# Second layer-norm's scale refinement moved from GPSIMD to VectorE, with the GNN phase's ScalarE and VectorE work reordered around it

A Trainium2 kernel in raw Bass, reviewed for correctness before it was run.

## The reference

~~~python
import numpy as np
import jax
import jax.numpy as jnp
def _softmax(x, axis=-1):
    return jax.nn.softmax(x, axis=axis)
def _gelu(x):
    return jax.nn.gelu(x, approximate=True)
def _silu(x):
    return jax.nn.silu(x)
def _sigmoid(x):
    return jax.nn.sigmoid(x)
def _layernorm(x, axis=-1, eps=1e-05):
    m = jnp.mean(x, axis=axis, keepdims=True)
    v = jnp.var(x, axis=axis, keepdims=True)
    return (x - m) / jnp.sqrt(v + eps)
def _scatter_add(tgt, idx, src, axis=0):
    return tgt.at[idx].add(src)
def _segment_sum(src, seg, n):
    return jax.ops.segment_sum(src, seg, n)
kernel_name = 'mk_adj_ffn_d1_adj_r2_6966b3'
def setup_inputs(seed: int=0):
    np.random.seed(seed)
    _w = jnp.asarray
    def _rec_inputs():
        import jax
        import jax.numpy as jnp
        _gk = jax.random.key(seed)
        x = -0.0003929 + 0.9999 * jax.random.normal(jax.random.fold_in(_gk, 1), (32, 256, 256), jnp.float32)
        _a = jax.random.bernoulli(jax.random.fold_in(_gk, 2), 0.0078125, (32, 256, 256))
        _a = jnp.logical_or(_a, jnp.swapaxes(_a, -1, -2))
        _a = jnp.logical_or(_a, jnp.eye(256, dtype=bool))
        _af = _a.astype(jnp.float32)
        _af = _af * jax.random.uniform(jax.random.fold_in(_gk, 3), (32, 256, 256), jnp.float32, 0.05, 1)
        adj = _af
        return (x, adj)
    x, adj = _rec_inputs()
    def _L0_gnn_setup():
        import jax, jax.numpy as jnp
        import numpy as np
        B, N, F_IN, F_HID, F_OUT = (32, 512, 256, 256, 256)
        def _gcn_layer(x, adj, W, b):
            support = jnp.einsum('bnf,fh->bnh', x, W)
            return jnp.einsum('bnm,bmh->bnh', adj, support) + b
        key = jax.random.key(seed)
        ks = jax.random.split(key, 8)
        def xavier(k, fan_in, fan_out):
            bound = float(np.sqrt(6.0 / (fan_in + fan_out)))
            return jax.random.uniform(k, (fan_in, fan_out), jnp.float32, -bound, bound)
        return {'batch_graph': jax.random.normal(ks[0], (B, N, F_IN), jnp.float32), 'adj': jax.random.uniform(ks[1], (B, N, N), jnp.float32), 'W1': xavier(ks[2], F_IN, F_HID), 'b1': jnp.zeros((F_HID,), jnp.float32), 'W2': xavier(ks[3], F_HID, F_HID), 'b2': jnp.zeros((F_HID,), jnp.float32), 'W3': xavier(ks[4], F_HID, F_OUT), 'b3': jnp.zeros((F_OUT,), jnp.float32)}
    _L0_gnn_all = _L0_gnn_setup()
    _L0_gnn_in = {k: v for k, v in _L0_gnn_all.items() if k in ('W1', 'b1', 'W2', 'b2', 'W3', 'b3')}
    del _L0_gnn_all
    def _L0_ffn_setup():
        import jax, jax.numpy as jnp
        import numpy as np
        D_MODEL = 256
        D_FF = 1024
        N_EXPERTS = 64
        K_ACTIVE = 2
        N_HASHES = 4
        LAYER_ID = 0
        SALT = 0.0
        BUCKET_SCALE = 8.0
        CAPACITY_FACTOR = 1.25
        key = jax.random.key(seed)
        k0, k1, k2, k3 = jax.random.split(key, 4)
        B, S = (4, 1024)
        hidden_states = jax.random.normal(k0, (B, S, D_MODEL), dtype=jnp.float32)
        W_hash = jax.random.normal(k1, (N_HASHES, D_MODEL), dtype=jnp.float32) / np.float32(np.sqrt(D_MODEL))
        W1 = jax.random.normal(k2, (N_EXPERTS, D_MODEL, D_FF), dtype=jnp.float32) * np.float32(1.0 / np.sqrt(D_MODEL))
        b1 = jnp.zeros((N_EXPERTS, D_FF), dtype=jnp.float32)
        W2 = jax.random.normal(k3, (N_EXPERTS, D_FF, D_MODEL), dtype=jnp.float32) * np.float32(1.0 / np.sqrt(D_FF))
        b2 = jnp.zeros((N_EXPERTS, D_MODEL), dtype=jnp.float32)
        return {'hidden_states': hidden_states, 'W_hash': W_hash, 'W1': W1, 'b1': b1, 'W2': W2, 'b2': b2}
    _L0_ffn_all = _L0_ffn_setup()
    _L0_ffn_in = {k: v for k, v in _L0_ffn_all.items() if k in ('W_hash', 'W1', 'b1', 'W2', 'b2')}
    del _L0_ffn_all
    return {'x': x, 'adj': adj, 'L0_gnn_W1': _L0_gnn_in['W1'], 'L0_gnn_b1': _L0_gnn_in['b1'], 'L0_gnn_W2': _L0_gnn_in['W2'], 'L0_gnn_b2': _L0_gnn_in['b2'], 'L0_gnn_W3': _L0_gnn_in['W3'], 'L0_gnn_b3': _L0_gnn_in['b3'], 'L0_ffn_W_hash': _L0_ffn_in['W_hash'], 'L0_ffn_W1': _L0_ffn_in['W1'], 'L0_ffn_b1': _L0_ffn_in['b1'], 'L0_ffn_W2': _L0_ffn_in['W2'], 'L0_ffn_b2': _L0_ffn_in['b2']}
def reference(x, adj, L0_gnn_W1, L0_gnn_b1, L0_gnn_W2, L0_gnn_b2, L0_gnn_W3, L0_gnn_b3, L0_ffn_W_hash, L0_ffn_W1, L0_ffn_b1, L0_ffn_W2, L0_ffn_b2):
    import jax
    import jax.numpy as jnp
    def _L0_gnn_ref(batch_graph, adj, W1, b1, W2, b2, W3, b3):
        import jax, jax.numpy as jnp
        import numpy as np
        B, N, F_IN, F_HID, F_OUT = (32, 512, 256, 256, 256)
        def _gcn_layer(x, adj, W, b):
            support = jnp.einsum('bnf,fh->bnh', x, W)
            return jnp.einsum('bnm,bmh->bnh', adj, support) + b
        x = jax.nn.relu(_gcn_layer(batch_graph, adj, W1, b1))
        x = jax.nn.relu(_gcn_layer(x, adj, W2, b2))
        out = _gcn_layer(x, adj, W3, b3)
        return out
    def _L0_ffn_ref(hidden_states, W_hash, W1, b1, W2, b2):
        import jax, jax.numpy as jnp
        import numpy as np
        D_MODEL = 256
        D_FF = 1024
        N_EXPERTS = 64
        K_ACTIVE = 2
        N_HASHES = 4
        LAYER_ID = 0
        SALT = 0.0
        BUCKET_SCALE = 8.0
        CAPACITY_FACTOR = 1.25
        B, S, D = hidden_states.shape
        T = B * S
        x = hidden_states.reshape(T, D)
        scores = x @ W_hash.T
        buckets = jnp.mod(jnp.floor(scores * BUCKET_SCALE + SALT).astype(jnp.int32) + LAYER_ID, N_EXPERTS)
        selected = buckets[:, :K_ACTIVE]
        flat_e = selected.reshape(-1)
        C = int(np.ceil(T * K_ACTIVE / N_EXPERTS * CAPACITY_FACTOR))
        oh = jax.nn.one_hot(flat_e, N_EXPERTS, dtype=jnp.int32)
        pos = jnp.sum((jnp.cumsum(oh, axis=0) - 1) * oh, axis=1)
        valid = pos < C
        pos_c = jnp.clip(pos, 0, C - 1)
        x_rep = jnp.repeat(x, K_ACTIVE, axis=0)
        buf = jnp.zeros((N_EXPERTS, C, D), dtype=x.dtype).at[flat_e, pos_c].add(jnp.where(valid[:, None], x_rep, 0.0))
        h = jax.nn.gelu(jnp.einsum('ecd,edf->ecf', buf, W1) + b1[:, None, :], approximate=False)
        y = jnp.einsum('ecf,efd->ecd', h, W2) + b2[:, None, :]
        out_pairs = jnp.where(valid[:, None], y[flat_e, pos_c], 0.0)
        out = out_pairs.reshape(T, K_ACTIVE, D).mean(axis=1)
        return out.reshape(B, S, D)
    x = x + _L0_gnn_ref(_layernorm(x, axis=-1), adj, L0_gnn_W1, L0_gnn_b1, L0_gnn_W2, L0_gnn_b2, L0_gnn_W3, L0_gnn_b3)
    x = x + _L0_ffn_ref(_layernorm(x, axis=-1), L0_ffn_W_hash, L0_ffn_W1, L0_ffn_b1, L0_ffn_W2, L0_ffn_b2)
    return x
_drawn_inputs = setup_inputs
def setup_inputs(seed=0):
    import zlib
    import numpy as np
    out = dict(_drawn_inputs(seed))
    spreads = {'L0_gnn_b1': (0.0, 0.1),
     'L0_gnn_b2': (0.0, 0.1),
     'L0_gnn_b3': (0.0, 0.1),
     'L0_ffn_b1': (0.0, 0.8),
     'L0_ffn_b2': (0.0, 0.761)}
    factors = {}
    for name, (base, spread) in spreads.items():
        noise = np.random.default_rng([zlib.crc32(name.encode()), seed]).standard_normal(out[name].shape)
        drawn = base * np.exp(spread * noise) if base else spread * noise
        out[name] = jnp.asarray(drawn.astype(out[name].dtype))
    for name, factor in factors.items():
        out[name] = (out[name] * factor).astype(out[name].dtype)
    return out
~~~

## The kernel before

This version passed the check below.

Parts that the change does not touch are left out, as marked.

~~~python
import concourse.bass as bass
from concourse import mybir
from contextlib import ExitStack
def gnn_then_hash_routed_experts(
    nc: bass.Bass,
    x: bass.AP,
    adj: bass.AP,
    gw1: bass.AP,
    gb1: bass.AP,
    gw2: bass.AP,
    gb2: bass.AP,
    gw3: bass.AP,
    gb3: bass.AP,
    w_hash: bass.AP,
    ew1: bass.AP,
    eb1: bass.AP,
    ew2: bass.AP,
    eb2: bass.AP,
    out: bass.AP,
):
    fp32 = mybir.dt.float32
    fp32r = mybir.dt.float32r
    bf16 = mybir.dt.bfloat16
    i32 = mybir.dt.int32
    ALU = mybir.AluOpType
    ACT = mybir.ActivationFunctionType
    AX = mybir.AxisListType
    P = 128
    B, N, D = x.shape
    E, _, F = ew1.shape
    K = 2
    T = B * N
    CAP = -(-(T * K * 5) // (E * 4))
    EPS = 1e-5
    BUCKET_SCALE = 8.0
    PAIRS = B // 2
    TPP = 2 * N // P
    KD = D // P
    NT = T // P
    JF = F // P
    WIDTHS = [128, 192, 256, CAP]
    PLAIN = 192
    HIDDEN_RING = 4
    FILL = P
    STRIDE = CAP + FILL
    CB = -(-CAP // P)
    SPARE = CB * P
    ROW = D + 4
    ID, WEIGHT = D, D + 1
    DROPPED = float(1 << 20)
    U = 4
    HALF = E // 2
    SENT = 16 * CB
    def blocks(w):
        return [(c, min(P, w - c * P)) for c in range(-(-w // P))]
    rows_hbm = nc.dram_tensor("expert_rows", (E * STRIDE, ROW), fp32, kind="Internal").ap()
# ... lines 57 to 59 left out
    with ctx:
        def sb(name, shape, dt=fp32):
            return ctx.enter_context(nc.sbuf_tensor(name, shape, dt))
        def sem(name):
            return ctx.enter_context(nc.semaphore(name))
# ... lines 65 to 69 left out
        with ExitStack() as first:
            def sb1(name, shape, dt=fp32):
                return first.enter_context(nc.sbuf_tensor(name, shape, dt))
# ... lines 73 to 103 left out
            stats = sb1("stats", [P, TPP, 6])
            mv = sb1("mv", [P, 2, TPP, 2])
            var_e = sb1("var_e", [P, 2, TPP])
            rstd = sb1("rstd", [P, 2, 4, TPP])
            shift = sb1("shift", [P, TPP])
            payload = sb1("payload", [P, K, TPP, ROW])
            prod = sb1("prod", [P, K * TPP, D])
# ... lines 111 to 143 left out
        ps = ctx.enter_context(nc.psum_tensor("ps", [P, 8, 512], fp32))
        T_BANK, Y_BANK, H1_BANK, S2_BANK, H2_BANK, S3_BANK, O3_BANK = 0, 1, 2, 3, 0, 1, 2
        PREFIX = ps[:, 3, 0:TPP * E]
        COUNTS = ps[:, 7, 0:E]
        XT_BANKS, H_BANK, H_BANKS, Y_BANK2 = ps[:, 0:2, :], 2, 4, 6
        def bank(b, g):
            return ps[:, 4 * g + b, :].rearrange("p (k n) -> p k n", k=2)
        def y_bank(c, m):
            return ps[0:m, Y_BANK2 + c // 2, (c % 2) * D:(c % 2) * D + D]
        S = {n: sem(n) for n in """
            adj_loaded x_loaded consts_in eb1_loaded consts_made
            adj_t_ps y_ps h1_ps s2_ps h2_ps s3_ps o3_ps
            gw1_hi gw1_lo adj_hi adj_lo y_lo s2_lo s3_lo adj_t_sb y_sb h1_sb s2_sb h2_sb s3_sb x1_made
            xn_made xb3_made scale_step shift_step scale_made scale2_made var_made newton_step cnt_made prefix_ps prefix_read run_made
            slots_made rows_made rows_copied x1_stored spare_zeroed rows_known y_bias total_ps count_made b1_ps b1_sb dve_step pool_step
            xt_ps xt_sb hid_ps gelu_done hid_hi hid_lo down_done xt_hi w1_hi w1_lo w2_hi y_made passed""".split()}
        rows_sent = [sem(f"rows_sent{k}") for k in range(K)]
        y_sent = [sem(f"y_sent{u}") for u in range(U)]
        filled = [sem(f"filled{u}") for u in range(U)]
        xr_loaded = [sem(f"xr_loaded{u}") for u in range(U)]
        w1_loaded = [sem(f"w1_loaded{u}") for u in range(U)]
        w2_loaded = [sem(f"w2_loaded{h}") for h in range(2)]
        w2_lo = [sem(f"w2_lo{h}") for h in range(2)]
        b2_loaded = [sem(f"b2_loaded{s}") for s in range(2)]
        N_CONSTS = 8
        block = ctx.enter_context(nc.Block())
        def expert(j, u):
            return 2 * j + u // 2 + HALF * (u % 2)
        def later(j, u, d):
            return j + (u + d) // U, (u + d) % U
        def uses(j, u):
            return 2 * j + u // 2 + 1
        def rounds_sent(eng, j, u, d):
            at, place = later(j, u, d)
            eng.wait_ge(y_sent[place], SENT * (at + 1))
        def counts_of(eng, which, j, ahead):
            n = U + (0 if is_last(j, E // U) else ahead)
            return nc.values_load_multi_w_load_instructions(
                count[0:1, bass.ds(U * j, n)], engines=(which,), min_val=0, max_val=CAP)[1]
        def by_width(eng, n, body):
            with eng.If(n < WIDTHS[0] + 1):
# ... lines 185 to 198 left out
        def pairs(eng, body):
            body(0)
            with eng.Fori(1, PAIRS - 1) as i:
                body(i)
            body(PAIRS - 1)
        def passed(eng):
            eng.sem_inc(S["passed"], 1)
        def is_first(i):
            return isinstance(i, int) and i == 0
        def is_last(i, n):
            return isinstance(i, int) and i == n - 1
        @block.sync
        def _(sp):
# ... lines 212 to 217 left out
            def store_x1(i):
                sp.wait_ge(S["x1_made"], 2 * i + 2)
                sp.dma_start(out[bass.ds(i * 2 * N, 2 * N), :].rearrange("(t p) d -> p t d", p=P),
                             x1[:, :, :]).then_inc(S["x1_stored"], 16)
            def load_w1(j, u):
                sp.dma_start(w1_sb[:, u, :, :], ew1[expert(j, u)].rearrange(
# ... lines 224 to 250 left out
            with sp.Fori(1, PAIRS) as i:
                sp.wait_ge(S["adj_t_ps"], 2 * i)
                load_adj(i)
                sp.wait_ge(S["xn_made"], 2 * i)
                sp.wait_ge(S["xb3_made"], i)
                load_x(i)
                store_x1(i - 1)
# ... lines 258 to 261 left out
            def load_rows(j, u, n):
# ... lines 263 to 265 left out
                def body(w):
                    full, rest = w // P, w % P
                    if full:
                        sp.dma_start(xr[:, u, 0:full, :], rows_hbm[bass.ds(row, full * P), :].rearrange(
                            "(c p) d -> p c d", p=P)).then_inc(xr_loaded[u], 16 if rest else 32)
                    if rest:
                        sp.dma_start(xr[0:rest, u, full, :], rows_hbm[bass.ds(
                            row + full * P, rest), :]).then_inc(xr_loaded[u], 16 if full else 32)
                by_width(sp, n, body)
            sp.wait_ge(S["count_made"], 1)
# ... lines 276 to 307 left out
            for u in range(U):
                sp.wait_ge(y_sent[u], SENT * (E // U))
        @block.gpsimd
        def _(pool):
            nc.gpsimd.memset(xr[:, :, :, :], 0.0)
            nc.gpsimd.memset(ones_f[:, :], 1.0)
            nc.gpsimd.memset(ones_b[:, :], 1.0)
            nc.gpsimd.memset(run_cnt[:, :], 0.0)
            nc.gpsimd.memset(minus_half[:, :], -0.5)
            nc.gpsimd.memset(payload[:, :, :, :], 1.0 / K)
            nc.gpsimd.memset(empty_row[:, :], 0.0).then_inc(S["pool_step"], 1)
            pool.wait_ge(S["pool_step"], 1)
            nc.gpsimd.memset(empty_row[:, ID:ID + 1], float(T))
            nc.gpsimd.affine_select(out=ident[:, :], in_=ones_f[:, :], compare_op=ALU.is_equal, fill=0.0, base=0,
                                    pattern=[[-1, P]], channel_multiplier=1)
            nc.gpsimd.affine_select(out=before[:, :], in_=ones_b[:, :], compare_op=ALU.is_gt, fill=0.0, base=0,
                                    pattern=[[1, P]], channel_multiplier=-1)
            nc.gpsimd.iota(expert_no[:, :], pattern=[[1, E]], base=0, channel_multiplier=0,
                           allow_small_or_imprecise_dtypes=True)
            nc.gpsimd.iota(spare_no[:, :], pattern=[[P, CB]], base=0, channel_multiplier=1,
                           allow_small_or_imprecise_dtypes=True)
            nc.gpsimd.iota(token_no[:, :, :], pattern=[[TPP * P, PAIRS], [P, TPP]], base=0, channel_multiplier=1,
                           allow_small_or_imprecise_dtypes=True).then_inc(S["consts_made"], 1)
            pool.wait_ge(S["consts_in"], 16 * N_CONSTS)
            def add_b3(i):
                pool.wait_ge(S["x_loaded"], 16 * (i + 1))
                if not is_first(i):
                    pool.wait_ge(S["x1_made"], 2 * i)
                nc.gpsimd.tensor_tensor(xb3[:, :, :], x_in[:, :, :],
                                        gb3_bc[:, :].unsqueeze(1).to_broadcast([P, TPP, D]),
                                        ALU.add).then_inc(S["xb3_made"], 1)
            def count_pair(i):
                pool.wait_ge(S["prefix_ps"], i + 1)
                nc.gpsimd.tensor_tensor(two_cnt[:, :, :], tile_cnt[:, 0:2, :], tile_cnt[:, 2:4, :],
                                        ALU.add).then_inc(S["pool_step"], 1)
                pool.wait_ge(S["pool_step"], 2 * i + 2)
                nc.gpsimd.tensor_tensor(run_cnt[:, :], run_cnt[:, :], two_cnt[:, 0, :], ALU.add).then_inc(S["pool_step"], 1)
                pool.wait_ge(S["pool_step"], 2 * i + 3)
                nc.gpsimd.tensor_tensor(run_cnt[:, :], run_cnt[:, :], two_cnt[:, 1, :], ALU.add).then_inc(S["run_made"], 1)
                pool.wait_ge(S["run_made"], i + 1)
            def send_rows(i, k):
                if k == 1:
                    pool.wait_ge(S["rows_copied"], i + 1)
                pool.wait_ge(S["slots_made"], i + 1)
                passed(pool)
                for t in range(TPP):
                    c = k * TPP + t
                    nc.gpsimd.indirect_dma_start(
                        out=rows_hbm, out_offset=bass.IndirectOffsetOnAxis(ap=slot[:, c:c + 1], axis=0),
                        in_=payload[:, k, t, :], in_offset=None, bounds_check=E * STRIDE - 1,
                        oob_is_err=False).then_inc(rows_sent[k], 16)
            def scales(which, n):
                r = rstd[:, which, :, :]
                at = 4 * (n - 1)
                def step(ins, k):
                    ins.then_inc(S["newton_step"], 1)
                    pool.wait_ge(S["newton_step"], at + k)
                pool.wait_ge(S["var_made"], n)
                step(nc.gpsimd.tensor_tensor(r[:, 0, :], var_e[:, which, :], minus_half[:, :], ALU.pow), 1)
                step(nc.gpsimd.tensor_tensor(r[:, 1, :], r[:, 0, :], r[:, 0, :], ALU.mult), 2)
                step(nc.gpsimd.tensor_tensor(r[:, 2, :], r[:, 1, :], var_e[:, which, :], ALU.mult), 3)
                passed(pool)
                step(nc.gpsimd.tensor_scalar(r[:, 1, :], r[:, 2, :], -0.5, 1.5, ALU.mult, ALU.add), 4)
                return nc.gpsimd.tensor_tensor(r[:, 3, :], r[:, 0, :], r[:, 1, :], ALU.mult)
            def first_scales(i, n):
                scales(0, n).then_inc(S["scale_step"], 1)
                pool.wait_ge(S["scale_step"], i + 1)
                nc.gpsimd.tensor_tensor(shift[:, :], mv[:, 0, :, 0], rstd[:, 0, 3, :],
                                        ALU.mult).then_inc(S["shift_step"], 1)
                pool.wait_ge(S["shift_step"], i + 1)
                passed(pool)
                nc.gpsimd.tensor_scalar(shift[:, :], shift[:, :], -1.0, None, ALU.mult).then_inc(S["scale_made"], 1)
            def second_scales(n):
                scales(1, n).then_inc(S["scale2_made"], 1)
            first_scales(0, 1)
            def adjacency_lo(i):
                for g in range(2):
                    pool.wait_ge(S["adj_hi"], 2 * i + g + 1)
                    nc.gpsimd.tensor_tensor(adj_lo[:, g, :, :], adj_t[:, g, :, :], adj_hi[:, g, :, :].bitcast(fp32),
                                            ALU.subtract).then_inc(S["adj_lo"], 1)
            def pair_of_graphs(i):
                if not is_first(i):
                    second_scales(2 * i + 1)
                add_b3(i)
                adjacency_lo(i)
                if not is_first(i) and not (isinstance(i, int) and i == 1):
                    send_rows(i - 2, 1)
                if not is_last(i, PAIRS):
                    first_scales(i + 1, 2 * i + 2)
                if not is_first(i):
                    count_pair(i - 1)
                    send_rows(i - 1, 0)
            for i in range(2):
                pair_of_graphs(i)
            with pool.Fori(2, PAIRS - 1) as i:
                pair_of_graphs(i)
            pair_of_graphs(PAIRS - 1)
            second_scales(2 * PAIRS)
            send_rows(PAIRS - 2, 1)
            def w1_lo_parts(j, u):
                for q in range(4):
                    pool.wait_ge(S["w1_hi"], 2 * (U * j + u) + q // 2 + 1)
                    cols = slice(q * F // 4, (q + 1) * F // 4)
                    nc.gpsimd.tensor_tensor(w1_lo[:, u % 2, :, cols], w1_sb[:, u, :, cols],
                                            w1_hi[:, u % 2, :, cols].bitcast(fp32), ALU.subtract).then_inc(S["w1_lo"], 1)
            def w2_lo_half(j, u):
                pool.wait_ge(S["w2_hi"], 2 * (U * j + u) + 2)
                nc.gpsimd.tensor_tensor(w2_low[:, u % 2, JF // 2:, :], w2_half[:, 1, :, :],
                                        w2_hi[:, u % 2, JF // 2:, :].bitcast(fp32), ALU.subtract).then_inc(w2_lo[1], 1)
            w1_lo_parts(0, 0)
            w2_lo_half(0, 0)
            count_pair(PAIRS - 1)
            for k in range(K):
                send_rows(PAIRS - 1, k)
            pool.wait_ge(S["x1_stored"], 16 * PAIRS)
            pool.wait_ge(S["spare_zeroed"], 16)
            pool.wait_ge(S["count_made"], 1)
            passed(pool)
            def send_results(j, u, n):
                def body(w):
# ... lines 428 to 432 left out
                    for c, m in cs:
                        nc.gpsimd.indirect_dma_start(
                            out=out, out_offset=bass.IndirectOffsetOnAxis(ap=row_i[0:m, u, c:c + 1], axis=0),
                            in_=y_out[0:m, u % 2, c, :], in_offset=None, bounds_check=T + SPARE - 1,
                            compute_op=ALU.add).then_inc(y_sent[u], SENT - 16 * (len(cs) - 1) if c == 0 else 16)
                by_width(pool, n, body)
            def w1_lo_where_split(j, u, n):
# ... lines 440 to 448 left out
            def round_of_sends(j):
                n = first_counts if is_first(j) else counts_of(pool, mybir.EngineType.Pool, j, 2)
                for u in range(U):
                    if not (is_last(j, E // U) and u == 3):
                        w2_lo_half(*later(j, u, 1))
                    if not (is_last(j, E // U) and u >= 2):
                        w1_lo_where_split(*later(j, u, 2), n[u + 2])
                    send_results(j, u, n[u])
            rounds(pool, round_of_sends)
        @block.scalar
        def _(act):
            act.wait_ge(S["consts_in"], 16 * N_CONSTS)
            def out_of_psum(to, frm, ready, done, g_no):
                act.wait_ge(ready, g_no + 1)
                nc.scalar.copy(to, frm).then_inc(done, 1)
            def relu_out(to, g, b, bias, ready, done, g_no):
                act.wait_ge(ready, g_no + 1)
                for hb in range(KD):
                    last = nc.scalar.activation(to[:, g, hb, :], bank(b, g)[:, hb, :], ACT.Relu,
                                                bias=bias[:, hb:hb + 1])
                last.then_inc(done, 1)
            nc.scalar.copy(gw1_hi[:, :, :], gw1_sb[:, :, :]).then_inc(S["gw1_hi"], 1)
            act.wait_ge(S["b1_ps"], 1)
            nc.scalar.copy(eb1_t[:, :, :].rearrange("p f e -> p (f e)"), ps[:, 3, :]).then_inc(S["b1_sb"], 1)
            def normalise(i, ts):
                if ts[0] == 0:
                    act.wait_ge(S["scale_made"], i + 1)
                for t in ts:
                    last = nc.scalar.activation(xn[:, t, :], x_in[:, t, :], ACT.Identity,
                                                scale=rstd[:, 0, 3, t:t + 1], bias=shift[:, t:t + 1])
                last.then_inc(S["xn_made"], 1)
            normalise(0, (0, 1))
            normalise(0, (2, 3))
            def copy_rows(i):
                act.wait_ge(S["rows_made"], i + 1)
                if not is_first(i):
                    act.wait_ge(rows_sent[1], 16 * TPP * i)
                nc.scalar.copy(payload[:, 1, :, 0:D], payload[:, 0, :, 0:D]).then_inc(S["rows_copied"], 1)
            def adjacencies_out(i):
                for g in range(2):
                    out_of_psum(adj_t[:, g, :, :], bank(T_BANK, g), S["adj_t_ps"], S["adj_t_sb"], 2 * i + g)
            adjacencies_out(0)
            def pair_of_graphs(i):
                for g in range(2):
                    if not is_first(i):
                        act.wait_ge(S["o3_ps"], 2 * (i - 1) + g + 1)
                    out_of_psum(adj_hi[:, g, :, :], bank(T_BANK, g), S["adj_t_ps"], S["adj_hi"], 2 * i + g)
                for g in range(2):
                    out_of_psum(y_hi[:, g, :, :], bank(Y_BANK, g), S["y_ps"], S["y_sb"], 2 * i + g)
                for g in range(2):
                    relu_out(h1_t, g, H1_BANK, gb1_sb, S["h1_ps"], S["h1_sb"], 2 * i + g)
                for g in range(2):
                    out_of_psum(s2_hi[:, g, :, :], bank(S2_BANK, g), S["s2_ps"], S["s2_sb"], 2 * i + g)
                for g in range(2):
                    relu_out(h2_t, g, H2_BANK, gb2_sb, S["h2_ps"], S["h2_sb"], 2 * i + g)
                if not is_first(i):
                    copy_rows(i - 1)
                for g in range(2):
                    out_of_psum(s3_hi[:, g, :, :], bank(S3_BANK, g), S["s3_ps"], S["s3_sb"], 2 * i + g)
                    if not is_last(i, PAIRS):
                        normalise(i + 1, (2 * g, 2 * g + 1))
                if not is_last(i, PAIRS):
                    adjacencies_out(i + 1)
            pairs(act, pair_of_graphs)
            def w2_hi_parts(j, u):
                i = U * j + u
                if not (is_first(j) and u < 2):
                    act.wait_ge(S["down_done"], i - 1)
                for h in range(2):
                    act.wait_ge(w2_loaded[h], 16 * (i + 1))
                    nc.scalar.copy(w2_hi[:, u % 2, h * JF // 2:(h + 1) * JF // 2, :],
                                   w2_half[:, h, :, :]).then_inc(S["w2_hi"], 1)
            act.wait_ge(w1_loaded[0], 16)
            for h in range(2):
                cols = slice(h * F // 2, (h + 1) * F // 2)
                nc.scalar.copy(w1_hi[:, 0, :, cols], w1_sb[:, 0, :, cols]).then_inc(S["w1_hi"], 1)
            w2_hi_parts(0, 0)
            copy_rows(PAIRS - 1)
            act.wait_ge(S["count_made"], 1)
            act.wait_ge(S["b1_sb"], 1)
            passed(act)
            def round_of_gelus(j):
                n = counts_of(act, mybir.EngineType.Activation, j, 0)
                for u in range(U):
                    i = U * j + u
                    bias = bass.ds(expert(j, u), 1)
                    def body(w):
# ... lines 536 to 548 left out
                        if not (is_first(j) and u == 0):
                            act.wait_ge(S["y_made"], i)
                        for c, m in blocks(P if w <= P else CAP):
                            last = nc.scalar.activation(y_bias[0:m, c, :], eb2_bc[0:m, u % 2, :], ACT.Copy,
                                                        scale=xr[0:m, u, c, WEIGHT:WEIGHT + 1])
                        last.then_inc(S["y_bias"], 1)
                    by_width(act, n[u], body)
                    if not (is_last(j, E // U) and u == 3):
                        w2_hi_parts(*later(j, u, 1))
            rounds(act, round_of_gelus)
        @block.vector
        def _(dve):
            PER_PAIR = 2 + 4 + 12
            made = {"base": 0, "n": 0}
            def step(ins):
                made["n"] += 1
                ins.then_inc(S["dve_step"], 1)
                dve.wait_ge(S["dve_step"], made["base"] + made["n"])
            def variances(which, src):
                for t in range(TPP):
                    last = nc.vector.bn_stats(stats[:, t, :], src(t))
                step(last)
                passed(dve)
                for t in range(TPP):
                    last = nc.vector.bn_aggr(mv[:, which, t, :], stats[:, t, :])
                step(last)
                nc.vector.tensor_scalar(var_e[:, which, :], mv[:, which, :, 1], EPS, None,
                                        ALU.add).then_inc(S["var_made"], 1)
            def lo_part(lo, frm, hi, hi_made, made_now, i, g):
                dve.wait_ge(S[hi_made], 2 * i + g + 1)
                nc.vector.tensor_tensor(lo[:, g, :, :], frm, hi[:, g, :, :].bitcast(fp32),
                                        ALU.subtract).then_inc(S[made_now], 1)
            def y_lo_of(i, g):
                lo_part(y_lo, bank(Y_BANK, g), y_hi, "y_sb", "y_lo", i, g)
            def s2_lo_of(i, g):
                lo_part(s2_lo, bank(S2_BANK, g), s2_hi, "s2_sb", "s2_lo", i, g)
            def s3_lo_of(i, g):
                lo_part(s3_lo, bank(S3_BANK, g), s3_hi, "s3_sb", "s3_lo", i, g)
            def first_variances(i):
                dve.wait_ge(S["x_loaded"], 16 * (i + 1))
                if not is_first(i):
                    dve.wait_ge(S["xn_made"], 2 * i)
                variances(0, lambda t: x_in[:, t, :])
            def residual(i):
                dve.wait_ge(S["xb3_made"], i + 1)
                if not is_first(i):
                    dve.wait_ge(S["x1_stored"], 16 * i)
                for g in range(2):
                    dve.wait_ge(S["o3_ps"], 2 * i + g + 1)
                    nc.vector.tensor_tensor(x1[:, 2 * g:2 * g + 2, :], bank(O3_BANK, g),
                                            xb3[:, 2 * g:2 * g + 2, :], ALU.add).then_inc(S["x1_made"], 1)
                dve.wait_ge(S["x1_made"], 2 * i + 2)
                passed(dve)
            def second_norm(i):
                variances(1, lambda t: x1[:, t, :])
                if not is_last(i, PAIRS):
                    for g in range(2):
                        y_lo_of(i + 1, g)
                dve.wait_ge(S["scale2_made"], i + 1)
                if not is_first(i):
                    dve.wait_ge(rows_sent[0], 16 * TPP * i)
                for t in range(TPP):
                    last = nc.vector.tensor_scalar(payload[:, 0, t, 0:D], x1[:, t, :], mv[:, 1, t, 0:1],
                                                   rstd[:, 1, 3, t:t + 1], ALU.subtract, ALU.mult)
                last.then_inc(S["rows_made"], 1)
                dve.wait_ge(S["rows_made"], i + 1)
                def scores(cs):
                    for c in cs:
                        ins = nc.vector.tensor_tensor_reduce(
                            out=prod[:, c, :], in0=payload[:, 0, c % TPP, 0:D], in1=hash_bc[:, c // TPP, :],
                            scale=1.0, scalar=0.0, op0=ALU.mult, op1=ALU.add, accum_out=score[:, c:c + 1])
                    return ins
                if is_last(i, PAIRS):
                    last = scores(range(K * TPP))
                else:
                    scores(range(3))
                    s2_lo_of(i + 1, 0)
                    scores(range(3, 6))
                    s2_lo_of(i + 1, 1)
                    last = scores(range(6, K * TPP))
                step(last)
                if not is_last(i, PAIRS) and not is_last(i, PAIRS - 1):
                    first_variances(i + 2)
                step(nc.vector.tensor_scalar(floor_i[:, 0, :], score[:, :], BUCKET_SCALE, None, ALU.mult))
                step(nc.vector.tensor_copy(floor_f[:, 0, :], floor_i[:, 0, :]))
                step(nc.vector.scalar_tensor_tensor(out=floor_f[:, 1, :], in0=score[:, :], scalar=BUCKET_SCALE,
                                                    in1=floor_f[:, 0, :], op0=ALU.mult, op1=ALU.is_lt))
                step(nc.vector.tensor_tensor(floor_f[:, 2, :], floor_f[:, 0, :], floor_f[:, 1, :], ALU.subtract))
                step(nc.vector.tensor_copy(floor_i[:, 1, :], floor_f[:, 2, :]))
                step(nc.vector.tensor_scalar(floor_i[:, 2, :], floor_i[:, 1, :], E - 1, None, ALU.bitwise_and))
                step(nc.vector.tensor_copy(bucket[:, :], floor_i[:, 2, :]))
                step(nc.vector.tensor_tensor(same[:, :], bucket[:, 0:TPP], bucket[:, TPP:2 * TPP], ALU.is_equal))
                step(nc.vector.tensor_tensor(
                    onehot[:, :, :, :].rearrange("p k t e -> p (k t) e"),
                    bucket[:, :].unsqueeze(2).to_broadcast([P, K * TPP, E]),
                    expert_no[:, :].unsqueeze(1).to_broadcast([P, K * TPP, E]), ALU.is_equal))
                if not is_first(i):
                    dve.wait_ge(S["run_made"], i)
                nc.vector.tensor_tensor(tile_cnt[:, :, :], onehot[:, 0, :, :], onehot[:, 1, :, :],
                                        ALU.add).then_inc(S["cnt_made"], 1)
            def slots(i, between=lambda: None):
                dve.wait_ge(S["prefix_ps"], i + 1)
                if not is_first(i):
                    for k in range(K):
                        dve.wait_ge(rows_sent[k], 16 * TPP * i)
                nc.vector.tensor_tensor(
                    picked[:, :].rearrange("p (k c) -> p k c", k=K),
                    onehot[:, :, :, :].rearrange("p k t e -> p k (t e)"),
                    PREFIX.unsqueeze(1).to_broadcast([P, K, TPP * E]), ALU.mult).then_inc(S["prefix_read"], 1)
                dve.wait_ge(S["prefix_read"], i + 2)
                step(nc.vector.tensor_reduce(pos[:, 0, :], picked[:, :].rearrange("p (c e) -> p c e", e=E), AX.X, ALU.add))
                between()
                step(nc.vector.tensor_tensor(pos[:, 0, TPP:2 * TPP], pos[:, 0, TPP:2 * TPP], same[:, :], ALU.add))
                nc.vector.scalar_tensor_tensor(out=pos[:, 1, :], in0=bucket[:, :], scalar=float(STRIDE),
                                               in1=pos[:, 0, :], op0=ALU.mult, op1=ALU.add)
                nc.vector.tensor_scalar(pos[:, 2, :], pos[:, 0, :], float(CAP), DROPPED, ALU.is_ge, ALU.mult)
                step(nc.vector.scalar_tensor_tensor(out=both[:, 0, :], in0=pos[:, 0, TPP:2 * TPP], scalar=float(CAP),
                                                    in1=same[:, :], op0=ALU.is_lt, op1=ALU.mult))
                nc.vector.tensor_scalar(both[:, 1, :], same[:, :], float(T), None, ALU.mult)
                number = token_no[:, bass.ds(i, 1), :].rearrange("p o t -> p (o t)")
                nc.vector.tensor_scalar(payload[:, 0, :, WEIGHT], both[:, 0, :], 1.0 / K, 1.0 / K, ALU.mult, ALU.add)
                nc.vector.tensor_copy(payload[:, 0, :, ID], number)
                step(nc.vector.tensor_tensor(slot[:, :], pos[:, 1, :], pos[:, 2, :], ALU.add))
                nc.vector.tensor_tensor(payload[:, 1, :, ID], both[:, 1, :], number,
                                        ALU.max).then_inc(S["slots_made"], 1)
                dve.wait_ge(S["slots_made"], i + 1)
            dve.sem_inc(S["prefix_read"], 1)
            first_variances(0)
            dve.wait_ge(S["gw1_hi"], 1)
            nc.vector.tensor_tensor(gw1_lo[:, :, :], gw1_sb[:, :, :], gw1_hi[:, :, :].bitcast(fp32),
                                    ALU.subtract).then_inc(S["gw1_lo"], 1)
            for g in range(2):
                y_lo_of(0, g)
            def pair_of_graphs(i):
                at = made["n"]
                if not isinstance(i, int):
                    made["base"] = (i - 1) * PER_PAIR
                if is_first(i):
                    first_variances(1)
                if not is_first(i):
                    s3_lo_of(i, 0)
                    slots(i - 1, lambda: s3_lo_of(i, 1))
                else:
                    for g in range(2):
                        s2_lo_of(i, g)
                    for g in range(2):
                        s3_lo_of(i, g)
                residual(i)
                second_norm(i)
                if not isinstance(i, int):
                    assert made["n"] - at == PER_PAIR, (made["n"] - at, PER_PAIR)
                    made["base"], made["n"] = 0, made["n"] + (PAIRS - 4) * PER_PAIR
            pair_of_graphs(0)
            with dve.Fori(1, PAIRS - 2) as i:
                pair_of_graphs(i)
            pair_of_graphs(PAIRS - 2)
            pair_of_graphs(PAIRS - 1)
            slots(PAIRS - 1)
            dve.wait_ge(S["total_ps"], 1)
            nc.vector.tensor_scalar(count[:, :].rearrange("p (a h) -> p h a", h=2),
                                    COUNTS.rearrange("p (h a) -> p h a", h=2), float(CAP), None,
                                    ALU.min).then_inc(S["count_made"], 1)
            dve.wait_ge(S["count_made"], 1)
            passed(dve)
            def hidden_parts(j, u, n):
                i = U * j + u
                def body(w):
                    for g in range(JF // 2):
# ... lines 717 to 721 left out
                        if w <= PLAIN:
                            nc.vector.tensor_copy(h_hi[:, fs, 0:w], ring).then_inc(S["hid_hi"], 1)
                        else:
                            dve.sem_inc(S["hid_hi"], 1)
                        dve.wait_ge(S["hid_hi"], JF // 2 * i + g + 1)
# ... lines 727 to 729 left out
            def rows_out(j, u, n):
                i = U * j + u
                def body(w):
# ... lines 733 to 735 left out
                    if w > PLAIN:
                        nc.vector.tensor_copy(xt_hi[:, u % 2, :, 0:w], XT_BANKS[:, :, 0:w]).then_inc(S["xt_hi"], 1)
                        dve.wait_ge(S["xt_hi"], i + 1)
                        nc.vector.tensor_tensor(xt_lo[:, u % 2, :, 0:w], XT_BANKS[:, :, 0:w],
                                                xt_hi[:, u % 2, :, 0:w].bitcast(fp32),
                                                ALU.subtract).then_inc(S["xt_sb"], 1)
                    else:
                        for k, done in enumerate((S["xt_hi"], S["xt_sb"])):
                            nc.vector.tensor_copy(xt[:, u % 2, k, 0:w], XT_BANKS[:, k, 0:w]).then_inc(done, 1)
# ... lines 745 to 758 left out
            def results_out(j, u, n):
# ... lines 760 to 762 left out
                nc.vector.scalar_tensor_tensor(out=row_no[:, u % 2, :], in0=ids, scalar=float(T),
                                               in1=spare_no[:, :], op0=ALU.is_ge, op1=ALU.mult).then_inc(S["rows_known"], 1)
                if not (is_first(j) and u < 2):
                    rounds_sent(dve, j, u, -2)
# ... lines 767 to 803 left out
        def _(pe):
# ... lines 805 to 824 left out
            def prefix(i):
                pe.wait_ge(S["cnt_made"], i + 1)
                if not is_first(i):
                    pe.wait_ge(S["run_made"], i)
                nc.tensor.matmul(PREFIX, before[:, :], tile_cnt[:, :, :].rearrange("p t e -> p (t e)"),
                                 start=True, stop=False)
# ... lines 831 to 834 left out
                nc.tensor.matmul(PREFIX, ones_b[:, :], run_cnt[:, :].unsqueeze(1).to_broadcast([P, TPP, E]),
                                 start=False, stop=True).then_inc(S["prefix_ps"], 1)
            def adjacencies_in(i):
                pe.wait_ge(S["adj_loaded"], 16 * (i + 1))
# ... lines 839 to 845 left out
            def pair_of_graphs(i):
                for g in range(2):
                    pe.wait_ge(S["xn_made"], 2 * i + g + 1)
                    pe.wait_ge(S["adj_t_sb"], 2 * i + g + 1)
                    product(bank(Y_BANK, g), lambda k, b: xn[:, 2 * g + k, half(b)],
# ... lines 851 to 859 left out
                for g in range(2):
# ... lines 861 to 863 left out
                    elif g == 0:
                        pe.wait_ge(S["prefix_read"], i)
                    product(bank(S2_BANK, g), lambda k, b: h1_t[:, g, k, half(b)],
                            lambda k: gw2_sb[:, k, :], S["s2_ps"])
# ... lines 868 to 885 left out
            prefix(PAIRS - 1)
            pe.wait_ge(S["run_made"], PAIRS)
            nc.tensor.matmul(COUNTS, ones_b[:, :], run_cnt[:, :], start=True, stop=True).then_inc(S["total_ps"], 1)
            pe.wait_ge(S["count_made"], 1)
# ... lines 890 to 944 left out
_INS = ['x', 'adj', 'L0_gnn_W1', 'L0_gnn_b1', 'L0_gnn_W2', 'L0_gnn_b2', 'L0_gnn_W3', 'L0_gnn_b3',
        'L0_ffn_W_hash', 'L0_ffn_W1', 'L0_ffn_b1', 'L0_ffn_W2', 'L0_ffn_b2']
_OUTS = [((32 * 256 + 384, 256), 'float32')]
def kernel(**inputs):
# ... lines 949 to 954 left out
    for name in _INS:
        a = _np.ascontiguousarray(inputs[name])
        arrays[f"in_{name}_dram"] = a
        args.append(nc.dram_tensor(f"in_{name}_dram", a.shape, _mybir.dt.from_np(a.dtype), kind="ExternalInput").ap())
    for i, (shape, dtype) in enumerate(_OUTS):
        dt = _mybir.dt.from_np(_np.dtype(dtype))
        args.append(nc.dram_tensor(f"out_{i}_dram", shape, dt, kind="ExternalOutput").ap())
# ... lines 962 to 966 left out
~~~

## The change

The change shortens the critical chain of the GNN phase. GPSIMD now supplies only the rough power for the second norm, and VectorE runs the Newton refinement itself. ScalarE evacuates S3, normalises the next pair and copies out its adjacency before it duplicates the routed rows. VectorE fills the gap between `bn_stats` and `bn_aggr` with the next pair's first `y_lo`, and makes both `s3_lo` halves before the slot arithmetic.

~~~diff
--- before.py
+++ after.py
@@ -153,9 +153,9 @@
         S = {n: sem(n) for n in """
             adj_loaded x_loaded consts_in eb1_loaded consts_made
             adj_t_ps y_ps h1_ps s2_ps h2_ps s3_ps o3_ps
             gw1_hi gw1_lo adj_hi adj_lo y_lo s2_lo s3_lo adj_t_sb y_sb h1_sb s2_sb h2_sb s3_sb x1_made
-            xn_made xb3_made scale_step shift_step scale_made scale2_made var_made newton_step cnt_made prefix_ps prefix_read run_made
+            xn_made xb3_made scale_made rough_made stats_made var_made newton_step cnt_made prefix_ps prefix_read run_made
             slots_made rows_made rows_copied x1_stored spare_zeroed rows_known y_bias total_ps count_made b1_ps b1_sb dve_step pool_step
             xt_ps xt_sb hid_ps gelu_done hid_hi hid_lo down_done xt_hi w1_hi w1_lo w2_hi y_made passed""".split()}
         rows_sent = [sem(f"rows_sent{k}") for k in range(K)]
         y_sent = [sem(f"y_sent{u}") for u in range(U)]
@@ -355,31 +355,27 @@
                     nc.gpsimd.indirect_dma_start(
                         out=rows_hbm, out_offset=bass.IndirectOffsetOnAxis(ap=slot[:, c:c + 1], axis=0),
                         in_=payload[:, k, t, :], in_offset=None, bounds_check=E * STRIDE - 1,
                         oob_is_err=False).then_inc(rows_sent[k], 16)
-            def scales(which, n):
-                r = rstd[:, which, :, :]
-                at = 4 * (n - 1)
+            def rough_rstd(which, n):
+                pool.wait_ge(S["var_made"], n)
+                return nc.gpsimd.tensor_tensor(rstd[:, which, 0, :], var_e[:, which, :], minus_half[:, :], ALU.pow)
+            def first_scales(i, n):
+                r = rstd[:, 0, :, :]
                 def step(ins, k):
                     ins.then_inc(S["newton_step"], 1)
-                    pool.wait_ge(S["newton_step"], at + k)
-                pool.wait_ge(S["var_made"], n)
-                step(nc.gpsimd.tensor_tensor(r[:, 0, :], var_e[:, which, :], minus_half[:, :], ALU.pow), 1)
+                    pool.wait_ge(S["newton_step"], 6 * i + k)
+                step(rough_rstd(0, n), 1)
                 step(nc.gpsimd.tensor_tensor(r[:, 1, :], r[:, 0, :], r[:, 0, :], ALU.mult), 2)
-                step(nc.gpsimd.tensor_tensor(r[:, 2, :], r[:, 1, :], var_e[:, which, :], ALU.mult), 3)
+                step(nc.gpsimd.tensor_tensor(r[:, 2, :], r[:, 1, :], var_e[:, 0, :], ALU.mult), 3)
                 passed(pool)
                 step(nc.gpsimd.tensor_scalar(r[:, 1, :], r[:, 2, :], -0.5, 1.5, ALU.mult, ALU.add), 4)
-                return nc.gpsimd.tensor_tensor(r[:, 3, :], r[:, 0, :], r[:, 1, :], ALU.mult)
-            def first_scales(i, n):
-                scales(0, n).then_inc(S["scale_step"], 1)
-                pool.wait_ge(S["scale_step"], i + 1)
-                nc.gpsimd.tensor_tensor(shift[:, :], mv[:, 0, :, 0], rstd[:, 0, 3, :],
-                                        ALU.mult).then_inc(S["shift_step"], 1)
-                pool.wait_ge(S["shift_step"], i + 1)
+                step(nc.gpsimd.tensor_tensor(r[:, 3, :], r[:, 0, :], r[:, 1, :], ALU.mult), 5)
+                step(nc.gpsimd.tensor_tensor(shift[:, :], mv[:, 0, :, 0], r[:, 3, :], ALU.mult), 6)
                 passed(pool)
                 nc.gpsimd.tensor_scalar(shift[:, :], shift[:, :], -1.0, None, ALU.mult).then_inc(S["scale_made"], 1)
             def second_scales(n):
-                scales(1, n).then_inc(S["scale2_made"], 1)
+                rough_rstd(1, n).then_inc(S["rough_made"], 1)
             first_scales(0, 1)
             def adjacency_lo(i):
                 for g in range(2):
                     pool.wait_ge(S["adj_hi"], 2 * i + g + 1)
@@ -500,16 +496,16 @@
                 for g in range(2):
                     out_of_psum(s2_hi[:, g, :, :], bank(S2_BANK, g), S["s2_ps"], S["s2_sb"], 2 * i + g)
                 for g in range(2):
                     relu_out(h2_t, g, H2_BANK, gb2_sb, S["h2_ps"], S["h2_sb"], 2 * i + g)
+                for g in range(2):
+                    out_of_psum(s3_hi[:, g, :, :], bank(S3_BANK, g), S["s3_ps"], S["s3_sb"], 2 * i + g)
+                if not is_last(i, PAIRS):
+                    for g in range(2):
+                        normalise(i + 1, (2 * g, 2 * g + 1))
+                    adjacencies_out(i + 1)
                 if not is_first(i):
                     copy_rows(i - 1)
-                for g in range(2):
-                    out_of_psum(s3_hi[:, g, :, :], bank(S3_BANK, g), S["s3_ps"], S["s3_sb"], 2 * i + g)
-                    if not is_last(i, PAIRS):
-                        normalise(i + 1, (2 * g, 2 * g + 1))
-                if not is_last(i, PAIRS):
-                    adjacencies_out(i + 1)
             pairs(act, pair_of_graphs)
             def w2_hi_parts(j, u):
                 i = U * j + u
                 if not (is_first(j) and u < 2):
@@ -557,18 +553,20 @@
                         w2_hi_parts(*later(j, u, 1))
             rounds(act, round_of_gelus)
         @block.vector
         def _(dve):
-            PER_PAIR = 2 + 4 + 12
+            PER_PAIR = 2 + 4 + 14
             made = {"base": 0, "n": 0}
             def step(ins):
                 made["n"] += 1
                 ins.then_inc(S["dve_step"], 1)
                 dve.wait_ge(S["dve_step"], made["base"] + made["n"])
-            def variances(which, src):
+            def variances(which, src, n, between=lambda: None):
                 for t in range(TPP):
                     last = nc.vector.bn_stats(stats[:, t, :], src(t))
-                step(last)
+                last.then_inc(S["stats_made"], 1)
+                between()
+                dve.wait_ge(S["stats_made"], n)
                 passed(dve)
                 for t in range(TPP):
                     last = nc.vector.bn_aggr(mv[:, which, t, :], stats[:, t, :])
                 step(last)
@@ -587,9 +585,9 @@
             def first_variances(i):
                 dve.wait_ge(S["x_loaded"], 16 * (i + 1))
                 if not is_first(i):
                     dve.wait_ge(S["xn_made"], 2 * i)
-                variances(0, lambda t: x_in[:, t, :])
+                variances(0, lambda t: x_in[:, t, :], 1 if is_first(i) else 2 * i)
             def residual(i):
                 dve.wait_ge(S["xb3_made"], i + 1)
                 if not is_first(i):
                     dve.wait_ge(S["x1_stored"], 16 * i)
@@ -599,13 +597,19 @@
                                             xb3[:, 2 * g:2 * g + 2, :], ALU.add).then_inc(S["x1_made"], 1)
                 dve.wait_ge(S["x1_made"], 2 * i + 2)
                 passed(dve)
             def second_norm(i):
-                variances(1, lambda t: x1[:, t, :])
-                if not is_last(i, PAIRS):
-                    for g in range(2):
-                        y_lo_of(i + 1, g)
-                dve.wait_ge(S["scale2_made"], i + 1)
+                if is_last(i, PAIRS):
+                    variances(1, lambda t: x1[:, t, :], 2 * PAIRS)
+                else:
+                    variances(1, lambda t: x1[:, t, :], 2 * i + 3, lambda: y_lo_of(i + 1, 0))
+                    y_lo_of(i + 1, 1)
+                dve.wait_ge(S["rough_made"], i + 1)
+                r = rstd[:, 1, :, :]
+                step(nc.vector.tensor_tensor(r[:, 1, :], r[:, 0, :], r[:, 0, :], ALU.mult))
+                step(nc.vector.tensor_tensor(r[:, 2, :], r[:, 1, :], var_e[:, 1, :], ALU.mult))
+                step(nc.vector.tensor_scalar(r[:, 1, :], r[:, 2, :], -0.5, 1.5, ALU.mult, ALU.add))
+                step(nc.vector.tensor_tensor(r[:, 3, :], r[:, 0, :], r[:, 1, :], ALU.mult))
                 if not is_first(i):
                     dve.wait_ge(rows_sent[0], 16 * TPP * i)
                 for t in range(TPP):
                     last = nc.vector.tensor_scalar(payload[:, 0, t, 0:D], x1[:, t, :], mv[:, 1, t, 0:1],
@@ -645,9 +649,9 @@
                 if not is_first(i):
                     dve.wait_ge(S["run_made"], i)
                 nc.vector.tensor_tensor(tile_cnt[:, :, :], onehot[:, 0, :, :], onehot[:, 1, :, :],
                                         ALU.add).then_inc(S["cnt_made"], 1)
-            def slots(i, between=lambda: None):
+            def slots(i):
                 dve.wait_ge(S["prefix_ps"], i + 1)
                 if not is_first(i):
                     for k in range(K):
                         dve.wait_ge(rows_sent[k], 16 * TPP * i)
@@ -656,9 +660,8 @@
                     onehot[:, :, :, :].rearrange("p k t e -> p k (t e)"),
                     PREFIX.unsqueeze(1).to_broadcast([P, K, TPP * E]), ALU.mult).then_inc(S["prefix_read"], 1)
                 dve.wait_ge(S["prefix_read"], i + 2)
                 step(nc.vector.tensor_reduce(pos[:, 0, :], picked[:, :].rearrange("p (c e) -> p c e", e=E), AX.X, ALU.add))
-                between()
                 step(nc.vector.tensor_tensor(pos[:, 0, TPP:2 * TPP], pos[:, 0, TPP:2 * TPP], same[:, :], ALU.add))
                 nc.vector.scalar_tensor_tensor(out=pos[:, 1, :], in0=bucket[:, :], scalar=float(STRIDE),
                                                in1=pos[:, 0, :], op0=ALU.mult, op1=ALU.add)
                 nc.vector.tensor_scalar(pos[:, 2, :], pos[:, 0, :], float(CAP), DROPPED, ALU.is_ge, ALU.mult)
@@ -685,10 +688,11 @@
                     made["base"] = (i - 1) * PER_PAIR
                 if is_first(i):
                     first_variances(1)
                 if not is_first(i):
-                    s3_lo_of(i, 0)
-                    slots(i - 1, lambda: s3_lo_of(i, 1))
+                    for g in range(2):
+                        s3_lo_of(i, g)
+                    slots(i - 1)
                 else:
                     for g in range(2):
                         s2_lo_of(i, g)
                     for g in range(2):
~~~

## The check

The check is the build for the chip, then a run in the instruction-level simulator with its race detector on. The run must end, and the outputs must be finite and agree with the reference within bounds. The ways it can end:

A. it passes
B. a data race: two accesses to the same memory (SBUF, PSUM or DRAM) that nothing orders, a PSUM bank conflict among them
C. a semaphore race: a wait that different increments can meet, or an increment or clear that is not ordered with a wait and can change what the wait sees
D. deadlock or hang: instructions wait on each other for ever, whether the build finds the cycle, the simulator stops, or the run times out
E. NaN or inf turns up in an output or on the way
F. wrong values: finite, but they differ from the reference by more than the check allows
G. a read of memory that was never written or still holds another tile's data, or an access out of bounds
H. the build refuses the kernel: no space, an operand or instruction that the hardware rules do not allow, or a check of the builder such as low-precision accumulation
I. the chip stops the program with an error

## The review, before the run

PAIRS = 16 and TPP = 4.

**Counts**
- `var_made`: `first_variances(m)` brings it to 2m (1 for m = 0) and `second_norm(i)` to 2i+3 (32 for the last). `first_scales(i+1, 2i+2)` and `second_scales(2i+1)` agree with this.
- `stats_made` follows the same sequence: 1, 2, 3, 4, and so on up to 32. The arguments `2 * i`, `2 * i + 3` and `2 * PAIRS` fit.
- `newton_step` is now raised only by `first_scales`, six times per call. `6 * i + k` is right for i = 0..15.
- `rough_made`: Pool makes one increment per pair, at the head of pair i+1 for norm i, and one after the loop. The wait for `i + 1` matches.
- `dve_step` in a loop trip: slots 4, second variances 1, Newton 4, scores 1, first variances 1, floor and one-hot 9. That is 20 = `2 + 4 + 14`, so the assertion holds.

**Deadlock**
- `second_norm(i)` now needs `y_sb` of pair i+1 before it raises `var_made`, and Pool's pair i+1 starts by waiting for that. `y_hi(i+1)` needs `o3_ps` of pair i, `xn_made` and `adj_t_sb` of i+1, and ScalarE past `copy_rows(i-1)`.
- Those rest on Pool's pair i and on VectorE's `second_norm(i-1)`, both earlier. `copy_rows(i-1)` needs `send_rows(i-2, 1)`, which is in Pool's pair i. No cycle is found.

**Scale buffers**
- Pool writes `rstd[:, 1, 0, :]` after `var_made`. VectorE reads it after `rough_made`, and the next `var_made` comes after those reads. `var_e[:, 1, :]` is covered by the same two semaphores.
- `rstd[:, 0]`, `shift` and `var_e[:, 0]` are protected by the `xn_made` wait in `first_variances`.
- `stats` is reused only after the `bn_aggr` step has been waited on.

**PSUM**
- S3 and Y share banks 1 and 5. Each `lo` read still waits for its `hi` copy, and O3 consumes `s3_lo` before the next Y. `adj_t` is rewritten only after the H2 products that used `adj_lo`.

**`payload`: the place that deserves the least trust**
- `copy_rows(m)` on ScalarE reads `payload[:, 0, :, 0:D]`. VectorE overwrites those columns in `second_norm(m+1)`. No VectorE wait names `rows_copied`, so the ordering was always indirect.
- Before, `copy_rows(i - 1)` preceded the `s3_hi` copies. `s3_lo_of(i, g)` waits for `s3_sb`, which proved that the row copy had finished.
- Now it follows the `s3_hi` copies, `normalise` and `adjacencies_out`, so `s3_sb` proves nothing about it.
- For i < 15 another edge replaces it. `y_lo_of(i + 1, 0)` waits for `y_sb`, raised in ScalarE's pair i+1, after `copy_rows(i-1)`.
- For i = 15 the branch `variances(1, lambda t: x1[:, t, :], 2 * PAIRS)` has no `y_lo_of`. Among the candidate edges that remain before the write are these:
  - `s3_sb` comes from ScalarE work before `copy_rows(14)`, and `o3_ps`, raised by TensorE, rests only on such work.
  - `rough_made >= 16` comes from `second_scales(2 * PAIRS)`, which Pool issues before `send_rows(PAIRS - 2, 1)`. Only that later call waits for `rows_copied >= 15`. Pool's latest such wait by then is 14, from `send_rows(13, 1)`.
  - `rows_sent[0] >= 16 * TPP * 15` counts k = 0 sends, which skip the `rows_copied` wait.
  - `slots(14)` waits for `rows_sent[1] >= 16 * TPP * 14`, which covers only copies 0..13.
  - `x1_stored` says nothing about `copy_rows(14)`.
- So ScalarE's read in `copy_rows(14)` and VectorE's write of pair 15's rows are unordered. In time the copy probably finishes well before O3, the residual and the statistics, so values may look right. A detector that follows semaphore order should still report the pair.
- `slots(i-1)` also writes the ID and WEIGHT columns of `payload` unordered with the copy now. Those columns are disjoint from `0:D`.

**Numerics**
- The Newton arithmetic is the same sequence in fp32. A bucket flip is possible but unlikely.

Chances: A 9%, B 82%, C 2%, D 3%, E 0.5%, F 2%, G 0.5%, H 0.5%, I 0.5%.

Forecast: B

## The result

The version failed with a data race.

~~~text
RaceCondition: Single-core race (core 0)
WRITE(payload) without proper synchronization with prior op READ(payload) which is Activation instruction #369, but this WRITE is only synchronized with Activation instructions through #368.
Prior Instruction I-2523 : ACT TensorCopy wait:S[rows_sent1]>=896 out=[dt.float32@payload_set+1040:[[2080, 128], [260, 4], [1, 256]]] in=[dt.float32@payload_set:[[2080, 128], [260, 4], [1, 256]]]  update:S[rows_copied]++1
Current Instruction I-6191 : DVE TensorScalarPtr wait:S[rows_sent0]>=960 out=[dt.float32@payload_set:[[2080, 128], [1, 256]]] in=[dt.float32@x1_set:[[1024, 128], [1, 256]], dt.float32@mv_set+8:[[16, 128], [1, 1]], dt.float32@rstd_set+28:[[32, 128], [1, 1]]] op0=AluOpType.subtract reverse0=False op1=AluOpType.mult reverse1=False apply_transpose=False is_tensor_scalar_addr=False is_scalar_tensor_tensor=False is_tensor_tensor_scan=False negate_second_output=False 
~~~

## The repair

A later version passed the same check. Against the failing version:

~~~diff
--- before.py
+++ after.py
@@ -604,18 +604,19 @@
                     variances(1, lambda t: x1[:, t, :], 2 * i + 3, lambda: y_lo_of(i + 1, 0))
                     y_lo_of(i + 1, 1)
                 dve.wait_ge(S["rough_made"], i + 1)
                 r = rstd[:, 1, :, :]
                 step(nc.vector.tensor_tensor(r[:, 1, :], r[:, 0, :], r[:, 0, :], ALU.mult))
                 step(nc.vector.tensor_tensor(r[:, 2, :], r[:, 1, :], var_e[:, 1, :], ALU.mult))
                 step(nc.vector.tensor_scalar(r[:, 1, :], r[:, 2, :], -0.5, 1.5, ALU.mult, ALU.add))
                 step(nc.vector.tensor_tensor(r[:, 3, :], r[:, 0, :], r[:, 1, :], ALU.mult))
                 if not is_first(i):
+                    dve.wait_ge(S["rows_copied"], i)
                     dve.wait_ge(rows_sent[0], 16 * TPP * i)
                 for t in range(TPP):
                     last = nc.vector.tensor_scalar(payload[:, 0, t, 0:D], x1[:, t, :], mv[:, 1, t, 0:1],
                                                    rstd[:, 1, 3, t:t + 1], ALU.subtract, ALU.mult)
                 last.then_inc(S["rows_made"], 1)
                 dve.wait_ge(S["rows_made"], i + 1)
                 def scores(cs):
                     for c in cs:
                         ins = nc.vector.tensor_tensor_reduce(
~~~

## Why

**The two instructions.** The reader is I-2523, an ACT TensorCopy that waits for `S[rows_sent1]>=896`. In `copy_rows(i)` that wait is `act.wait_ge(rows_sent[1], 16 * TPP * i)`. With TPP = 4, 896 = 16 · 4 · 14, so this is `copy_rows(14)`, which ScalarE calls in `pair_of_graphs(15)`.

The writer is I-6191, a DVE instruction that waits for `S[rows_sent0]>=960`. That is 16 · 4 · 15, so it belongs to `second_norm(15)`. The offsets `mv_set+8` and `rstd_set+28` are `mv[:, 1, 0, 0]` and `rstd[:, 1, 3, 0]`, so it is the t = 0 write to `payload[:, 0, t, 0:D]`. The copy reads `payload[:, 0, :, 0:D]`, and the two overlap.

**What ordered them before.** VectorE never waited for `rows_copied`. In the passing version ScalarE ran `copy_rows(i - 1)` before the `s3_hi` copies. VectorE's `s3_lo_of(i, g)` waits for `s3_sb`, which those copies raise, so that wait also proved the row copy done.

**What the change did.** It moved `copy_rows(i - 1)` to the end of ScalarE's `pair_of_graphs`, behind the `s3_hi` copies, `normalise` and `adjacencies_out`. After that, `s3_sb` says nothing about the copy.

For pairs 1 to 14 another edge remains. `second_norm(i)` calls `y_lo_of(i + 1, 0)`, which waits for `y_sb` from ScalarE's next pair, behind `copy_rows(i - 1)`. The last pair takes `variances(1, lambda t: x1[:, t, :], 2 * PAIRS)` and has no next pair.

In ScalarE's last pair `normalise` and `adjacencies_out` are skipped, so the copy comes directly after the second `s3_hi` copy. This fits the message: VectorE is synchronised through Activation instruction #368, and the read is #369.

**Why the other waits do not help.**
- `rough_made` at 16 comes from `second_scales(2 * PAIRS)`. Pool issues that before `send_rows(PAIRS - 2, 1)`, the only send that waits for `rows_copied` at 15.
- `rows_sent[0]` counts k = 0 sends, which do not wait for `rows_copied`.
- `slots(14)` waits for `rows_sent[1]` at 896, which covers copies 0 to 13 only.

**The repair.** It adds one line, `dve.wait_ge(S["rows_copied"], i)`, before the payload write. Copies 0 to i − 1 raise the semaphore to i. For i = 15 the wait is met only when `copy_rows(14)` has completed, because the copy itself carries the increment.

This orders the write behind the read, so it cures the fault and does not merely silence the check. It cannot hang on itself: `copy_rows(14)` needs rows of pair 14, sends through pair 13 and ScalarE's earlier work, and none of these depends on VectorE's write for pair 15. For pairs 1 to 14 it repeats an order that `y_sb` already gives.

**What has nothing to do with it.** The repaired version keeps the Newton steps on VectorE, `rough_made`, `stats_made`, the `newton_step` numbering, the new `PER_PAIR` and the order of the `s3_lo` halves, and it passes. The `ID` and `WEIGHT` columns that `slots` writes lie outside the copied `0:D`.

Calling `copy_rows` before the `s3_hi` copies again would also restore the old order, but would give up the new schedule; not run with the rest of the change. The evidence does not show whether any value came out wrong, since the message names only the missing order.

## On a chip

The order is missing from the program itself, so a chip could let VectorE overwrite the rows while ScalarE still copies them, and the second-choice rows of pair 14 would then carry pair 15's features. By the code it would seldom happen: `s3_lo_of(15, 1)` and `slots(14)` already wait for everything the copy needs, and the residual, the statistics and the Newton steps follow before the write. No chip run is shown; this rests on the code and on the Trainium skill's "Trainium Architecture — The Big Picture", which says that engines run in parallel and are ordered only by semaphores.

## The review in hindsight

The review was right in letter, buffer and trip: it named `copy_rows(14)` against VectorE's write of pair 15's rows, which are the two instructions in the message.

The step that decided it was to ask what had ordered `payload` when no VectorE wait names `rows_copied`. It found the indirect edge through `s3_sb` and saw that moving `copy_rows(i - 1)` behind the `s3_hi` copies cut it. It then looked for a substitute in the inner pairs and in the last pair separately. The inner pairs had `y_lo_of(i + 1, 0)`; the last pair had no such call.

It also closed the tempting substitutes with numbers. `rough_made` at 16 is issued before the Pool wait for `rows_copied` at 15, and `rows_sent[1]` at 896 reaches no further than copy 13. The run contradicts none of its statements about the other semaphores, and the repaired version keeps all of that code and passes.

## What to carry to other kernels

When an instruction moves within one engine's stream, list every buffer it reads or writes and find the wait that told other engines it was done. That wait may name a semaphore raised by a later instruction, so moving the first behind the second can break an order that no line states. Check peeled first and last trips on their own, because an edge that comes from the next trip does not exist in the last. Where a buffer is overwritten, look for a wait on a semaphore that the reading instruction itself raises, as `rows_copied` is in the repair, and check that its count covers the last read before the write; an order that rests on another instruction's semaphore has to be proved again after each reordering.
